# A change to a kernel

A Trainium2 kernel in raw Bass. Each change is traced through the code before it is run; then its result is given, and at the end why.

## The inputs

From the reference program:

~~~python
kernel_name = 'mk_decoder_preln_d1_seqx_r8_6e700e'
~~~

The reference program's inputs, by name, type and shape:

~~~text
x: float32 [2, 512, 128]
ctx_768: float32 [2, 77, 96]
L0_attn_W_qkv: float32 [384, 128]
L0_attn_W_o: float32 [128, 128]
L0_xattn_Wq: float32 [128, 128]
L0_xattn_bq: float32 [128]
L0_xattn_Wk: float32 [96, 128]
L0_xattn_bk: float32 [128]
L0_xattn_Wv: float32 [96, 128]
L0_xattn_bv: float32 [128]
L0_xattn_W1: float32 [128, 256]
L0_xattn_b1: float32 [256]
L0_xattn_W2: float32 [256, 128]
L0_xattn_b2: float32 [128]
L0_ffn_gate_w: float32 [128, 8]
L0_ffn_w1: float32 [8, 128, 512]
L0_ffn_w2: float32 [8, 512, 128]
~~~

## The kernel

This version passes the check below. Parts that the changes do not touch are left out, as marked.

~~~python
from contextlib import ExitStack
import numpy as np
import concourse.bass as bass
from concourse import mybir
F32 = mybir.dt.float32
BF16 = mybir.dt.bfloat16
F32R = mybir.dt.float32r
ALU = mybir.AluOpType
ACT = mybir.ActivationFunctionType
AX = mybir.AxisListType
P = 128
B, S, C, H = 2, 512, 128, 16
HD = C // H
NT = S // P
M, CT = 77, 96
MP = 80
E, CAP, FF = 8, 2 * S // 8, 512
NC = FF // P
G = 4
NG = H // G
SCALE = float(np.float32(HD ** -0.5))
EPS = 1e-5
PARTS = 3
SLOT_ROWS = PARTS * PARTS * HD
ALIBI = SLOT_ROWS
MAXROW = P - 2
VW = 32
def max_units(kind):
    if kind == "cross":
        return [(t, tuple(range(G)), M) for t in range(NT)]
    return ([(3, (h,), 4 * P) for h in range(G)] + [(2, (h,), 3 * P) for h in range(G)]
            + [(1, (0, 1), 2 * P), (1, (2, 3), 2 * P), (0, (0, 1, 2, 3), P)])
def exp_units(kind):
    if kind == "cross":
        return [(S * h, S, [(h, 0, 0, 0)]) for h in range(G)]
    units = []
    for a in (0, 2):
        for h in (a, a + 1):
            units.append((2 * S * h, S, [(h, 0, 0, 0)]))
            units.append((2 * S * h + S, S, [(h, 1, 0, 1), (h, 3, 3 * P, 3)]))
        units.append((2 * S * G + S * (a // 2), S, [(a, 2, 0, 2), (a + 1, 2, 2 * P, 2)]))
    return units
def schedule():
    order = []
    add = order.append
    def step(n, ahead=(), soon=(), later=()):
        kind = KIND(n)
        exp = [("scores", n, i) for i in range(len(exp_units(kind)))]
        mx = [("max", m, i) for m in ahead for i in range(len(max_units(KIND(m))))]
        n_slots = max(len(exp), len(mx))
        chunks = []
        if n not in FIRST:
            chunks = [("values", n - 1, j) for j in range(NT if KIND(n - 1) == "self" else 1)] + [("values_out", n - 1)]
        soon, later = list(soon), list(later)
        lead = 3 if n_slots > 6 else 1
        for i in range(n_slots):
            if i < len(exp):
                add(exp[i])
            for _ in range(-(-len(mx) // (n_slots - i))):
                add(mx.pop(0))
            if i >= 1:
                for _ in range(-(-len(soon) // (n_slots - i))):
                    add(soon.pop(0))
            if not chunks and not soon and later:
                for _ in range(-(-len(later) // (n_slots - i))):
                    add(later.pop(0))
            if chunks and i >= lead + (chunks[0][0] == "values_out"):
                add(chunks.pop(0))
        order.extend(chunks + soon + later)
        for m in ahead:
            add(("negmax", m))
    def out(*groups):
        return [("output", n) for n in groups]
    for m in (0, 1):
        order.extend(("max", m, i) for i in range(len(max_units("self"))))
        add(("negmax", m))
    step(0, [2])
    step(1, [3])
    step(2, [4], out(0))
    step(3, [5], out(1))
    step(4, [6], out(2))
    step(5, [7], out(3) + [("onT", 0), ("residual", 0), ("xnT", 1, 0), ("q2", 0)])
    step(6, [], out(4, 5)[:1], out(5))
    step(7, [8, 9], out(6)[:0], out(6))
    step(8, [10], [], out(7) + [("onT", 1), ("residual", 1), ("xnT", 1, 1), ("q2", 1)])
    step(9, [11], [], out(8))
    step(10, [], [], out(9))
    step(11, [], [], out(10))
    def mlp(b):
        return [("onT", 2 + b), ("hidden", b, 0), ("hidden", b, 1), ("mlp", b), ("xnT", 2, b), ("gate", b)]
    order.extend([("values", 11, 0), ("values_out", 11), ("output", 11)])
    order.extend(mlp(0))
    for m in (12, 13):
        order.extend(("max", m, i) for i in range(len(max_units("cross"))))
        add(("negmax", m))
    top = [("top", 0, r) for r in range(ROUNDS)]
    step(12, [14], [], top[0:4])
    step(13, [15], top[4:8], out(12))
    step(14, [], top[8:12], out(13))
    step(15, [], top[12:16], out(14))
    order.extend([("values", 15, 0), ("values_out", 15), ("output", 15), ("slots", 0)])
    order.extend(mlp(1))
    order.extend([("choose", 0), ("gather", 0), ("turn", 0), ("choose", 1)])
    for k in range(B * E):
        add(("experts_hidden", k))
        if k + 1 == E:
            add(("slots", 1))
            add(("choose", E))
        if k + 1 < B * E:
            add(("gather", k + 1))
            add(("turn", k + 1))
        add(("experts_out", k))
        if k + 2 < B * E and k + 2 != E:
            add(("choose", k + 2))
        if k < E - 1:
            order.extend(("top", 1, r) for r in range(3 * k, min(3 * k + 3, ROUNDS)))
        add(("combine", k))
        if (k + 1) % E == 0:
            add(("finish", k // E))
    return order
GROUPS = [("self", b, g) for b in range(B) for g in range(NG)] + [("cross", b, g) for b in range(B) for g in range(NG)]
NGR = len(GROUPS)
ROUNDS = CAP // 8
FIRST = (0, 12)
def KIND(n):
    return GROUPS[n][0]
MX_FIRST, ST_FIRST = [0], [0]
for _kind, _, _ in GROUPS:
    MX_FIRST.append(MX_FIRST[-1] + len(max_units(_kind)))
    ST_FIRST.append(ST_FIRST[-1] + len(exp_units(_kind)))
def play(handlers):
    for what, *args in schedule():
        if what in handlers:
            handlers[what](*args)
def decoder_block(nc, x, first, ctxw, late, rows, k_fixed, q_fixed, k2_fixed, mw1, mw2, out):
    MXB, STB = 3, 3
    ctx = ExitStack()
    with ctx:
        def sb(name, shape, dt=F32):
            return ctx.enter_context(nc.sbuf_tensor(name, shape, dt))
        def sem(name):
            return ctx.enter_context(nc.semaphore(name))
        def cut(tile, *widths):
            at, res = 0, []
            for w in widths:
                res.append(tile[:, at:at + w])
                at += w
            return res
        ps = [ctx.enter_context(nc.psum_tensor(f"bank{i}", [P, 512], F32)) for i in range(8)]
        mx_banks = [ps[2], ps[3], ps[6]]
        st_banks = [ps[4], ps[5], ps[7]]
        pv_bank, tp_bank = ps[0], ps[1]
# ... lines 153 to 155 left out
        xnT = sb("xnT", [P, B, S])
# ... lines 157 to 183 left out
        nmT = [sb(f"nmT{i}", [2 * G, S], BF16) for i in range(2)]
# ... lines 185 to 187 left out
        onT = sb("onT", [P, S])
# ... lines 189 to 205 left out
        hidden = [prob[0][:, i * S:(i + 1) * S] for i in range(2)]
        xin = [prob[1][:, i * CAP:(i + 1) * CAP] for i in range(2)]
        q_scr = [nc.dram_tensor(f"q_scr{i}", (PARTS, HD * H, S), BF16, kind="Internal").ap() for i in range(2 * B)]
        k_scr = [nc.dram_tensor(f"k_scr{b}", (PARTS, HD * H, S), BF16, kind="Internal").ap() for b in range(B)]
        k2_scr = nc.dram_tensor("k2_scr", (PARTS, HD * H, B * MP), BF16, kind="Internal").ap()
# ... lines 211 to 244 left out
        s_nmT = sem("s_nmT")
# ... lines 246 to 250 left out
        s_oT = sem("s_oT")
# ... lines 252 to 287 left out
        def _(sp):
            def stack_q(i, b):
                sp.wait_ge(s_qparts, i + 1)
                sp.dma_start(q_scr[i].rearrange("p c s -> c p s"), qparts[i % 2][:]).then_inc(s_qscr, 16)
                sp.wait_ge(s_qscr, 16 * (i + 1))
                rows = PARTS * HD
                if i >= B:
                    sp.wait_ge(s_st, ST_FIRST[NG * (b + 1)])
                for p in range(PARTS):
                    src = q_scr[i][p].rearrange("(d h) s -> d (h s)", d=HD).unsqueeze(0).to_broadcast([PARTS, HD, H * S])
                    sp.dma_start(Qs[b][rows * p:rows * p + rows].rearrange("p h s -> p (h s)"), src)\
                        .then_inc(s_qstack[i], 16)
            def stack_k(i, tile, scr, buf, width):
                sp.wait_ge(s_kparts, i + 1)
                sp.dma_start(scr.rearrange("p c s -> c p s"), buf[:, :, 0:width]).then_inc(s_kscr, 16)
                sp.wait_ge(s_kscr, 16 * (i + 1))
                rows = PARTS * HD
                src = scr.rearrange("p (d h) s -> (p d) (h s)", d=HD)
                for r in range(PARTS):
                    sp.dma_start(tile[rows * r:rows * r + rows].rearrange("p h s -> p (h s)"), src)\
                        .then_inc(s_kstack[i], 16)
            xv = x.rearrange("b (t p) c -> p b t c", p=P)
            sp.dma_start(x_sb[:, 0], xv[:, 0]).then_inc(s_x[0], 16)
            sp.dma_start(first_sb[:], first).then_inc(s_first, 16)
            sp.dma_start(x_sb[:, 1], xv[:, 1]).then_inc(s_x[1], 16)
            sp.dma_start(ctxw_sb[:], ctxw).then_inc(s_ctxw, 16)
            sp.dma_start(Ks[0][SLOT_ROWS:P], k_fixed).then_inc(s_fixed[0], 16)
            sp.dma_start(Qs[0][SLOT_ROWS:P], q_fixed).then_inc(s_fixed[0], 16)
            sp.dma_start(late_sb[:], late).then_inc(s_late, 16)
            sp.dma_start(rows_sb[:], rows.partition_broadcast(P)).then_inc(s_late, 16)
            stack_q(0, 0)
            stack_k(0, Ks[0], k_scr[0], kparts[0], S)
            sp.dma_start(Ks[1][SLOT_ROWS:P], k_fixed).then_inc(s_fixed[1], 16)
            sp.dma_start(Qs[1][SLOT_ROWS:P], q_fixed).then_inc(s_fixed[1], 16)
            stack_q(1, 1)
            stack_k(1, Ks[1], k_scr[1], kparts[1], S)
            sp.dma_start(K2s[SLOT_ROWS:P], k2_fixed).then_inc(s_fixed2, 16)
            stack_k(2, K2s, k2_scr, kparts[0], B * MP)
            def negmax(n):
                kind, b, g = GROUPS[n]
                sp.wait_ge(s_nmT, n + 1)
                sp.dma_start(Qs[b][MAXROW:P, G * g:G * g + G], nmT[n % 2][:]).then_inc(s_nmrow[n % 2], 16)
                if n == 2 * NG:
                    sp.wait_ge(s_st, ST_FIRST[B * NG])
                    sp.dma_start(mw1_sb, mw1).then_inc(s_moew, 16)
                    sp.dma_start(mw2_sb, mw2).then_inc(s_moew, 16)
            def finish(b):
                sp.wait_ge(s_fin, b + 1)
                sp.dma_start(out.rearrange("b (t p) c -> p b t c", p=P)[:, b], x_sb[:, b]).then_inc(s_out, 16)
            play({"negmax": negmax, "q2": lambda b: stack_q(B + b, b), "finish": finish})
            sp.wait_ge(s_out, 16 * B)
        @block.gpsimd
        def _(pool):
            links = 0
            def link(ins):
                nonlocal links
                links += 1
                ins.then_inc(s_pool, 1)
                pool.wait_ge(s_pool, links)
            def rstd_of(n, b):
                pool.wait_ge(s_var, n + 1)
                pool.tensor_tensor(rstd[:, NT * b:NT * b + NT], veps[:, NT * b:NT * b + NT], neghalf[:],
                                   ALU.pow).then_inc(s_rstd, 1)
            def split_keys(i, width):
                pool.wait_ge(s_kfull, i + 1)
                if i >= 2:
                    pool.wait_ge(s_kscr, 16 * (i - 1))
                p, f, r = kparts[i % 2], full[1][:, 0:width], rest[1][:, 0:width]
                link(pool.tensor_copy(p[:, 0, 0:width], f))
                link(pool.tensor_tensor(r, f, p[:, 0, 0:width], ALU.subtract))
                link(pool.tensor_copy(p[:, 1, 0:width], r))
                pool.tensor_tensor(p[:, 2, 0:width], r, p[:, 1, 0:width], ALU.subtract).then_inc(s_kparts, 1)
                pool.wait_ge(s_kparts, i + 1)
            link(pool.memset(neghalf[:], -0.5))
            pool.memset(V2s[:], 0.0).then_inc(s_vpad, 1)
            pool.memset(Vs[0][:], 0.0).then_inc(s_vpad, 1)
            rstd_of(0, 0)
            link(pool.memset(maskb[:], 0.0))
            pool.affine_select(out=maskb[:], in_=maskb[:], compare_op=ALU.is_ge, fill=-1e30, base=0,
                               pattern=[[-1, P]], channel_multiplier=1).then_inc(s_const, 1)
            pool.wait_ge(s_vpad, 2)
            pool.memset(V2s[:, :, :, HD:HD + 1], 1.0).then_inc(s_vpad, 1)
            pool.memset(Vs[0][:, :, :, HD:HD + 1], 1.0).then_inc(s_vpad, 1)
            rstd_of(1, 1)
            split_keys(0, S)
            pool.memset(Vs[1][:], 0.0).then_inc(s_vpad, 1)
            pool.wait_ge(s_vpad, 5)
            pool.memset(Vs[1][:, :, :, HD:HD + 1], 1.0).then_inc(s_vpad, 1)
            split_keys(1, S)
            split_keys(2, B * MP)
            link(pool.memset(ones[:], 1.0))
            def scores(n, i):
                if KIND(n) == "cross":
                    return
                at, width, blocks = exp_units("self")[i]
                pool.wait_ge(s_exp, ST_FIRST[n] + i + 1)
                nb = len(blocks)
                if nb == 1:
                    v = prob[n % 2][:, at:at + P].unsqueeze(1)
                else:
                    step = blocks[1][2]
                    v = prob[n % 2][:, at:at + S].rearrange("p (n s) -> p n s", s=P)[:, 0:step // P + 1:step // P, :]
                pool.affine_select(out=v, in_=v, compare_op=ALU.is_ge, fill=0.0, base=0,
                                   pattern=[[0, nb], [1, P]], channel_multiplier=-1).then_inc(s_causal, 1)
            play({"scores": scores,
                  "residual": lambda b: rstd_of(B + b, b),
                  "mlp": lambda b: rstd_of(2 * B + b, b)})
        @block.scalar
        def _(act):
            def copy_xnT(i, b, bank):
                act.wait_ge(s_xnTp, i + 1)
                act.copy(xnT[:, b], bank[:]).then_inc(s_xnT, 1)
            def copy_values(b):
                act.wait_ge(s_vp, b + 1)
                act.wait_ge(s_vpad, 4 + 2 * b)
                act.copy(Vs[b][:, :, :, 0:HD], v_banks[b][:].rearrange("p (t h d) -> p t h d", t=NT, d=HD))\
                    .then_inc(s_v, 1)
            def copy_keys(i, width):
                act.wait_ge(s_kp, i + 1)
                if i >= 1:
                    act.wait_ge(s_kparts, i)
                if i < B:
                    act.copy(full[1][:, 0:width], k_banks[i][:, 0:width]).then_inc(s_kfull, 1)
                else:
                    act.activation(full[1][:, 0:width], k_banks[i][:, 0:width], ACT.Identity, bias=bk_sb[:, 0:1])\
                        .then_inc(s_kfull, 1)
# ... lines 414 to 421 left out
            act.wait_ge(s_late, 32)
            copy_keys(2, B * MP)
            def negmax_out(n):
                act.wait_ge(s_nmTp, n + 1)
                if n >= 2:
                    act.wait_ge(s_nmrow[n % 2], 16 * (n // 2))
                act.copy(nmT[n % 2][:], pv_bank[:].bitcast(BF16)[0:2 * G, 0:S]).then_inc(s_nmT, 1)
            def scores(n, i):
                rows = P if KIND(n) == "self" else M
                at, width, blocks = exp_units(KIND(n))[i]
                seq = ST_FIRST[n] + i
                act.wait_ge(s_st, seq + 1)
                if n >= 2:
                    act.wait_ge(s_pv, n - 1)
                act.activation(prob[n % 2][0:rows, at:at + width], st_banks[seq % STB][0:rows, 0:width],
                               ACT.Exp).then_inc(s_exp, 1)
            def values_out(n):
                act.wait_ge(s_pv, n + 1)
                if n >= 2:
                    act.wait_ge(s_oTp, n - 1)
                act.copy(oT[n % 2][:], pv_bank[:]).then_inc(s_oT, 1)
            def hidden_mlp(b, j):
                act.wait_ge(s_h1p, 2 * b + j + 1)
                act.activation(h1[b][:, j], tp_bank[:], ACT.Relu, bias=b1_sb[:, j:j + 1]).then_inc(s_h1, 1)
            def gate(b):
                act.wait_ge(s_gz, b + 1)
                act.activation(pr[b][:], pr[b][:], ACT.Exp).then_inc(s_gexp, 1)
            def turn(k):
                act.wait_ge(s_turn, k + 1)
                if k >= 2:
                    act.wait_ge(s_comb, k - 1)
                act.copy(scatter[k % 2][:], turn_bank[:].rearrange("p (t s) -> p t s", t=NT)).then_inc(s_scatter, 1)
            def experts_hidden(k):
                act.wait_ge(s_hid, k + 1)
                if k >= 2:
                    act.wait_ge(s_yp, k - 1)
                act.activation(hidden[k % 2], hid_banks[k % 2][:], ACT.Gelu).then_inc(s_gelu, 1)
            def experts_out(k):
                act.wait_ge(s_yp, k + 1)
                act.wait_ge(s_pslot, k + 1)
                if k >= 2:
                    act.wait_ge(s_comb, k - 1)
                act.activation(ys[k % 2][:, 0], y_bank[:, 0:C], ACT.Copy, scale=pslot[k % 2][:, 0:1])\
                    .then_inc(s_yhi, 1)
            play({"negmax": negmax_out, "scores": scores, "values_out": values_out,
                  "xnT": lambda ln, b: copy_xnT(B * ln + b, b, tp_bank), "hidden": hidden_mlp, "gate": gate,
                  "turn": turn, "experts_hidden": experts_hidden, "experts_out": experts_out})
        @block.vector
        def _(dve):
            links = 0
            def link(ins):
                nonlocal links
                links += 1
                ins.then_inc(s_dve, 1)
                dve.wait_ge(s_dve, links)
            def statistics(b):
                for t in range(NT):
                    ins = dve.bn_stats(stats[:, t], x_sb[:, b, t])
                link(ins)
                for t in range(NT):
                    ins = dve.bn_aggr(mv[:, NT * b + t], stats[:, t])
                link(ins)
                dve.tensor_scalar(veps[:, NT * b:NT * b + NT], mv[:, NT * b:NT * b + NT, 1], EPS, None, ALU.add)\
                    .then_inc(s_var, 1)
            def normalise_tokens(n, b):
                dve.wait_ge(s_rstd, n + 1)
                for t in range(NT):
                    i = NT * b + t
                    ins = dve.tensor_scalar(xn[:, b, t], x_sb[:, b, t], mv[:, i, 0:1], rstd[:, i:i + 1],
                                            ALU.subtract, ALU.mult)
                ins.then_inc(s_xn, 1)
                dve.wait_ge(s_xn, n + 1)
            def split_queries(i, bank, bias):
                dve.wait_ge(s_qp, i + 1)
                p, f, r = qparts[i % 2], full[0][:], rest[0][:]
                if i >= 2:
                    dve.wait_ge(s_qscr, 16 * (i - 1))
                dve.tensor_scalar(f, bank[:], bias, SCALE, ALU.add, ALU.mult).then_inc(s_qfull, 1)
                dve.wait_ge(s_qfull, i + 1)
                link(dve.tensor_copy(p[:, 0], f))
                link(dve.tensor_tensor(r, f, p[:, 0], ALU.subtract))
                link(dve.tensor_copy(p[:, 1], r))
                dve.tensor_tensor(p[:, 2], r, p[:, 1], ALU.subtract).then_inc(s_qparts, 1)
# ... lines 505 to 516 left out
            for b in range(B):
                v = V2s[:, b, :, 0:HD]
                dve.tensor_tensor(v, v, bv_sb.rearrange("p (h d) -> p h d", d=HD), ALU.add).then_inc(s_v2, 1)
            def maxima(n, i):
                t, heads, keys = max_units(KIND(n))[i]
                seq = MX_FIRST[n] + i
                dve.wait_ge(s_mx, seq + 1)
                bank = mx_banks[seq % MXB][:, 0:len(heads) * keys].rearrange("p (h k) -> p h k", k=keys)
                dve.tensor_reduce(nmax[n % 2][:, t, heads[0]:heads[0] + len(heads)], bank, AX.X, ALU.max,
                                  negate=True).then_inc(s_mxfree, 1)
            def negmax(n):
                dve.wait_ge(s_mxfree, MX_FIRST[n + 1])
                if n >= 2:
                    dve.wait_ge(s_nmTp, n - 1)
                link(dve.tensor_copy(nmp[n % 2][:, :, 0, :], nmax[n % 2][:]))
                dve.tensor_tensor(nmp[n % 2][:, :, 1, :], nmax[n % 2][:], nmp[n % 2][:, :, 0, :], ALU.subtract)\
                    .then_inc(s_nmp, 1)
            def output(n):
                kind, b, g = GROUPS[n]
                dve.wait_ge(s_oTp, n + 1)
                tp = tp_bank[:].rearrange("p (t h w) -> p t h w", t=NT, w=VW)
                link(dve.reciprocal(rden[:], tp[:, :, :, HD]))
                w = G * HD
                o = on[b][:, :, w * g:w * g + w].rearrange("p t (h d) -> p t h d", d=HD)
                dve.tensor_tensor(o, tp[:, :, :, 0:HD], rden[:].unsqueeze(3).to_broadcast([P, NT, G, HD]),
                                  ALU.mult).then_inc(s_on, 1)
                dve.wait_ge(s_on, n + 1)
            def copy_onT(i):
                dve.wait_ge(s_onTp, i + 1)
                dve.tensor_copy(onT[:], tp_bank[:]).then_inc(s_onT, 1)
            def add_residual(i, b):
                dve.wait_ge(s_resp, i + 1)
                xb = x_sb[:, b].rearrange("p t c -> p (t c)")
                dve.tensor_tensor(xb, tp_bank[:], xb, ALU.add).then_inc(s_res, 1)
                dve.wait_ge(s_res, i + 1)
                if i >= B:
                    link(dve.tensor_tensor(x_sb[:, b], x_sb[:, b], b2_sb.unsqueeze(1).to_broadcast([P, NT, C]),
                                           ALU.add))
                statistics(b)
                normalise_tokens(B + i, b)
            def split_tokens(ln, b):
                if ln < 2:
                    return
                link(dve.tensor_copy(xns[b][:, 0], xn[:, b]))
                dve.tensor_tensor(xns[b][:, 1], xn[:, b], xns[b][:, 0], ALU.subtract).then_inc(s_xns, 1)
            def gate(b):
                dve.wait_ge(s_gate, b + 1)
                z = tp_bank[:, 0:NT * E].rearrange("p (n e) -> p n e", e=E)
                link(dve.tensor_reduce(gmax[:], z, AX.X, ALU.max))
                dve.tensor_tensor(pr[b][:], z, gmax[:].unsqueeze(2).to_broadcast([P, NT, E]), ALU.subtract)\
                    .then_inc(s_gz, 1)
                dve.wait_ge(s_gexp, b + 1)
                link(dve.tensor_reduce(gsum[:], pr[b][:], AX.X, ALU.add))
                link(dve.reciprocal(gsum[:], gsum[:]))
                dve.tensor_tensor(pr[b][:], pr[b][:], gsum[:].unsqueeze(2).to_broadcast([P, NT, E]), ALU.mult)\
                    .then_inc(s_pr, 1)
                dve.wait_ge(s_pr, b + 1)
                link(dve.tensor_copy(prs[b][:, :, :, 0], pr[b][:]))
                dve.tensor_tensor(prs[b][:, :, :, 1], pr[b][:], prs[b][:, :, :, 0], ALU.subtract).then_inc(s_prs, 1)
                dve.wait_ge(s_prT, b + 1)
                dve.tensor_copy(work[b], tp_bank[0:E, :]).then_inc(s_work, 1)
                dve.wait_ge(s_work, b + 1)
            def top(b, r):
                link(dve.max(top8[:], work[b]))
                link(dve.match_replace(work[b], top8[:], work[b], -1.0))
            def slots(b):
                link(dve.tensor_scalar(sel[b], work[b], 0.0, None, ALU.is_lt))
                link(dve.tensor_tensor_scan(slot[b], sel[b], ones[:], 0.0, ALU.add, ALU.mult))
                dve.tensor_tensor(slot[b], slot[b], sel[b], ALU.mult).then_inc(s_slot, 1)
                dve.wait_ge(s_slotT, b + 1)
                dve.tensor_copy(slT[b][:], tp_bank[:, 0:NT * E].rearrange("p (t n) -> p t n", t=NT)).then_inc(s_slT, 1)
                dve.wait_ge(s_slT, b + 1)
            def choose(k):
                b, e = divmod(k, E)
                if k >= 2:
                    dve.wait_ge(s_turn, k - 1)
                dve.tensor_tensor(onehot[k % 2][:], iota_sb.unsqueeze(1).to_broadcast([P, NT, CAP]),
                                  slT[b][:, :, e:e + 1].to_broadcast([P, NT, CAP]), ALU.is_equal)\
                    .then_inc(s_onehot, 1)
            def gather(k):
                dve.wait_ge(s_gather, k + 1)
                if k >= 2:
                    dve.wait_ge(s_hid, k - 1)
                bank = gather_banks[k % 2]
                dve.tensor_copy(xin[k % 2], bank[:, 0:CAP]).then_inc(s_xin, 1)
                if k >= 2:
                    dve.wait_ge(s_y, k - 1)
                dve.tensor_reduce(pslot[k % 2][:], bank[:, CAP:CAP + 2], AX.X, ALU.add).then_inc(s_pslot, 1)
            def experts_out(k):
                dve.wait_ge(s_yhi, k + 1)
                dve.wait_ge(s_pslot, k + 1)
                dve.scalar_tensor_tensor(ys[k % 2][:, 1], y_bank[:, 0:C], pslot[k % 2][:, 0:1], ys[k % 2][:, 0],
                                         ALU.mult, ALU.subtract).then_inc(s_y, 1)
            def finish(b):
                dve.wait_ge(s_comb, E * (b + 1))
                xb = x_sb[:, b].rearrange("p t c -> p (t c)")
                dve.tensor_tensor(xb, comb_bank[:], xb, ALU.add).then_inc(s_fin, 1)
            play({"max": maxima, "negmax": negmax, "output": output, "onT": copy_onT,
                  "residual": lambda b: add_residual(b, b), "mlp": lambda b: add_residual(B + b, b),
                  "q2": lambda b: split_queries(B + b, tp_bank, bq_sb[:, 0:1]),
                  "xnT": split_tokens, "gate": gate, "top": top, "slots": slots, "choose": choose,
                  "gather": gather, "experts_out": experts_out, "finish": finish})
        @block.tensor
        def _(pe):
            def transposed(bank, tiles):
                for t in range(NT):
                    src = tiles(t)
                    ins = pe.transpose(bank[0:src.shape[1], t * P:t * P + P], src, ident_sb)
                return ins
            pe.wait_ge(s_first, 16)
            for b in range(B):
                pe.wait_ge(s_xn, b + 1)
                transposed(ps[2 + b], lambda t: xn[:, b, t]).then_inc(s_xnTp, 1)
                pe.wait_ge(s_xnT, b + 1)
                pe.matmul(k_banks[b][:], wqkvT_sb[:, C:2 * C], xnT[:, b], start=True, stop=True).then_inc(s_kp, 1)
                pe.matmul(q_banks[b][:], wqkvT_sb[:, 0:C], xnT[:, b], start=True, stop=True).then_inc(s_qp, 1)
                for t in range(NT):
                    ins = pe.matmul(v_banks[b][:, t * C:(t + 1) * C], xnT[:, b, t * P:(t + 1) * P],
# ... lines 635 to 650 left out
            def operands(n):
                kind, b, g = GROUPS[n]
                if kind == "self":
                    return Qs[b][:, G * g:G * g + G], Ks[b][:, G * g:G * g + G]
                return Qs[b][:, G * g:G * g + G], K2s[:, G * g:G * g + G, MP * b:MP * b + M]
            def max_scores(n, i):
                kind, b, g = GROUPS[n]
                q, k = operands(n)
# ... lines 659 to 672 left out
                for j, h in enumerate(heads):
                    ins = pe.matmul(bank[:, j * keys:(j + 1) * keys], q[0:MAXROW, h, t * P:(t + 1) * P],
                                    k[0:MAXROW, h, 0:keys], start=(j == 0), stop=(kind == "cross"),
                                    skip_group_check=True)
                    if kind == "self":
                        ins = pe.matmul(bank[:, (j + 1) * keys - P:(j + 1) * keys], identb[:], maskb[:],
                                        start=False, stop=True, skip_group_check=True)
                ins.then_inc(s_mx, 1)
            def negmax(n):
                if n >= 2:
                    pe.wait_ge(s_oT, pv_issued)
                    pe.wait_ge(s_nmT, n)
                elif n == 1:
                    pe.wait_ge(s_nmT, n)
                pe.wait_ge(s_nmp, n + 1)
                for t in range(NT):
                    ins = pe.transpose(pv_bank[:].bitcast(BF16)[0:2 * G, t * P:(t + 1) * P],
                                       nmp[n % 2][:, t].rearrange("p i h -> p (i h)"), identb[:])
                ins.then_inc(s_nmTp, 1)
            def scores(n, i):
                kind, b, g = GROUPS[n]
                q, k = operands(n)
                at, width, blocks = exp_units(kind)[i]
                seq = ST_FIRST[n] + i
                if i == 0:
                    pe.wait_ge(s_nmrow[n % 2], 16 * (n // 2 + 1))
                if seq >= STB:
                    pe.wait_ge(s_exp, seq - STB + 1)
                for m, (h, j, col, qt) in enumerate(blocks):
                    rows, keys = (P, k[:, h, j * P:(j + 1) * P]) if kind == "self" else (M, k[:, h, :])
                    ins = pe.matmul(st_banks[seq % STB][0:rows, col:col + S - qt * P], keys, q[:, h, qt * P:S],
                                    start=(m == 0), stop=True, skip_group_check=True)
                ins.then_inc(s_st, 1)
            pv_issued = 0
            def values(n, j):
                nonlocal pv_issued
                kind, b, g = GROUPS[n]
                if j == 0:
                    if kind == "self":
                        pe.wait_ge(s_causal, ST_FIRST[n + 1])
                    else:
                        pe.wait_ge(s_exp, ST_FIRST[n + 1])
                        pe.wait_ge(s_v2, B)
                    if n > 0:
                        pe.wait_ge(s_oT, n)
                    pe.wait_ge(s_nmT, nm_issued)
                last = NT - 1 if kind == "self" else 0
                for h, at, qt in sorted((h, at + col, qt) for at, _, bl in exp_units(kind) for h, jj, col, qt in bl
                                        if jj == j):
                    v, rows = (Vs[b][:, j, G * g + h, :], P) if kind == "self" else (V2s[:, b, G * g + h, :], M)
                    ins = pe.matmul(pv_bank[VW * h:VW * h + VW, qt * P:S], v,
                                    prob[n % 2][0:rows, at:at + S - qt * P], start=(j == 0), stop=(j == last),
                                    tile_position=(0, VW * h), skip_group_check=True)
                if j == last:
                    ins.then_inc(s_pv, 1)
                    pv_issued = n + 1
            nm_issued = 0
            def negmax_counted(n):
                nonlocal nm_issued
                negmax(n)
                nm_issued = n + 1
            tp_user = None
            def take_tp(user):
                nonlocal tp_user
                if tp_user:
                    pe.wait_ge(*tp_user)
                tp_user = user
            def output(n):
                pe.wait_ge(s_oT, n + 1)
                take_tp((s_on, n + 1))
                transposed(tp_bank, lambda t: oT[n % 2][:, t * P:(t + 1) * P]).then_inc(s_oTp, 1)
            def turn_on(i):
                pe.wait_ge(s_on, NG * (i + 1))
                take_tp((s_onT, i + 1))
                transposed(tp_bank, lambda t: on[i % B][:, t]).then_inc(s_onTp, 1)
            def residual(b):
                pe.wait_ge(s_late, 32)
                pe.wait_ge(s_onT, b + 1)
                take_tp((s_res, b + 1))
                for t in range(NT):
                    ins = pe.matmul(tp_bank[:, t * C:(t + 1) * C], onT[:, t * P:(t + 1) * P], woT_sb, start=True,
                                    stop=True)
                ins.then_inc(s_resp, 1)
            def turn_xn(ln, b):
                i = B * ln + b
                pe.wait_ge(s_xn, i + 1)
                take_tp((s_xnT, i + 1))
                transposed(tp_bank, lambda t: xn[:, b, t]).then_inc(s_xnTp, 1)
            def q2(b):
                pe.wait_ge(s_xnT, B + b + 1)
                take_tp((s_qfull, B + b + 1))
                pe.matmul(tp_bank[:], wq_sb, xnT[:, b], start=True, stop=True).then_inc(s_qp, 1)
            def hidden_mlp(b, j):
                pe.wait_ge(s_onT, B + b + 1)
                take_tp((s_h1, 2 * b + j + 1))
                pe.matmul(tp_bank[:], w1_sb[:, j * C:(j + 1) * C], onT[:], start=True, stop=True).then_inc(s_h1p, 1)
            def mlp(b):
                pe.wait_ge(s_h1, 2 * b + 2)
                take_tp((s_res, B + b + 1))
                for t in range(NT):
                    for j in range(2):
                        ins = pe.matmul(tp_bank[:, t * C:(t + 1) * C], h1[b][:, j, t * P:(t + 1) * P],
                                        w2_sb[:, j * C:(j + 1) * C], start=(j == 0), stop=(j == 1),
                                        skip_group_check=True)
                ins.then_inc(s_resp, 1)
            def gate(b):
                pe.wait_ge(s_xnT, 2 * B + b + 1)
                take_tp((s_gz, b + 1))
                for t in range(NT):
                    ins = pe.matmul(tp_bank[:, t * E:(t + 1) * E], xnT[:, b, t * P:(t + 1) * P], gw_sb, start=True,
                                    stop=True)
                ins.then_inc(s_gate, 1)
                pe.wait_ge(s_pr, b + 1)
                take_tp((s_work, b + 1))
                transposed(tp_bank, lambda t: pr[b][:, t]).then_inc(s_prT, 1)
            def slots(b):
                pe.wait_ge(s_slot, b + 1)
                take_tp((s_slT, b + 1))
                for t in range(NT):
                    ins = pe.transpose(tp_bank[:, t * E:(t + 1) * E], slot[b][:, t * P:(t + 1) * P],
                                       ident_sb[0:E, 0:E])
                ins.then_inc(s_slotT, 1)
            def gather(k):
                b, e = divmod(k, E)
                pe.wait_ge(s_onehot, k + 1)
# ... lines 798 to 809 left out
                ins.then_inc(s_gather, 1)
            def turn(k):
                if k >= 1:
                    pe.wait_ge(s_scatter, k)
                transposed(turn_bank, lambda t: onehot[k % 2][:, t].bitcast(F32)).then_inc(s_turn, 1)
            def experts_hidden(k):
                b, e = divmod(k, E)
                if k == 0:
# ... lines 818 to 824 left out
                ins.then_inc(s_hid, 1)
            def experts_out(k):
                b, e = divmod(k, E)
                pe.wait_ge(s_gelu, k + 1)
                if k >= 1:
                    pe.wait_ge(s_y, k)
                for c in range(NC):
                    ins = pe.matmul(y_bank[:, 0:C], hidden[k % 2][:, c * CAP:(c + 1) * CAP], mw2_sb[:, e, c],
                                    start=(c == 0), stop=(c == NC - 1))
                ins.then_inc(s_yp, 1)
            def combine(k):
                b, e = divmod(k, E)
                pe.wait_ge(s_y, k + 1)
                pe.wait_ge(s_scatter, k + 1)
                if e == 0 and b:
                    pe.wait_ge(s_fin, b)
                for t in range(NT):
                    for i in range(2):
                        ins = pe.matmul(comb_bank[:, t * C:(t + 1) * C], scatter[k % 2][:, t], ys[k % 2][:, i],
                                        start=(e == 0 and t == 0 and i == 0), stop=(e == E - 1 and i == 1),
                                        skip_group_check=True)
                ins.then_inc(s_comb, 1)
            play({"max": max_scores, "negmax": negmax_counted, "scores": scores, "values": values, "output": output,
                  "onT": turn_on, "residual": residual, "xnT": turn_xn, "q2": q2, "hidden": hidden_mlp, "mlp": mlp,
                  "gate": gate, "slots": slots, "gather": gather, "turn": turn, "experts_hidden": experts_hidden,
                  "experts_out": experts_out, "combine": combine})
def bf16_parts(v):
    out = []
    for _ in range(PARTS):
        hi = (v.view(np.uint32) & np.uint32(0xFFFF0000)).view(np.float32)
        out.append((hi.view(np.uint32) >> 16).astype(np.uint16))
        v = (v - hi).astype(np.float32)
    return np.stack(out)
def fixed_rows(rows, width):
    out = np.zeros((P - SLOT_ROWS, H, width), np.uint16)
    for row, bits in rows:
        out[row - SLOT_ROWS] = bits
    return out
def shape_constants():
    slopes = np.float32([(2.0 ** -0.5) ** (i + 1) for i in range(H)])
    alibi = bf16_parts(np.ascontiguousarray(-(slopes[:, None] * np.arange(S, dtype=np.float32)[None, :])))
    one = np.uint16(0x3F80)
    return {
        "k_fixed": fixed_rows([(ALIBI + i, alibi[i]) for i in range(PARTS)] + [(MAXROW, one), (MAXROW + 1, one)], S),
        "q_fixed": fixed_rows([(ALIBI + i, one) for i in range(PARTS)], S),
        "k2_fixed": fixed_rows([(MAXROW, one), (MAXROW + 1, one)], B * MP),
    }
def kernel(x, ctx_768, L0_attn_W_qkv, L0_attn_W_o, L0_xattn_Wq, L0_xattn_bq, L0_xattn_Wk, L0_xattn_bk,
# ... lines 873 to 877 left out
    def channel_first(w):
        return w.reshape(w.shape[0], H, HD).transpose(0, 2, 1).reshape(w.shape[0], C)
# ... lines 880 to 900 left out
    for name, v in data.items():
        v = np.ascontiguousarray(v)
        arrays[f"in_{name}"] = v
        t = nc.dram_tensor(f"in_{name}", v.shape, mybir.dt.from_np(v.dtype), kind="ExternalInput").ap()
        args[name] = t.bitcast(BF16) if v.dtype == np.uint16 else t
    out = nc.dram_tensor("out", (B, S, C), F32, kind="ExternalOutput").ap()
# ... lines 907 to 910 left out
~~~

## The check

Each version is built for the chip and then run in the instruction-level simulator with its race detector on. The run must end, and the outputs must be finite and agree with the reference within bounds. A version can fail by a data race, a semaphore race, a deadlock, NaN or inf, wrong values, a read of memory that it has not written, or a refusal by the build. The simulator fills memory that was never written with NaN and refuses most reads of bytes that still belong to an earlier tile. The race detector takes semaphore waits and drains, with what follows from them, as order. Queue order serves between TensorE's matmuls and transposes, except in the row-tile case below; on another engine it does not order a compute instruction's write after an earlier compute instruction's read, whatever the distance. It also counts as data races, when nothing orders them, two engines on one PSUM bank and 32-partition quadrant, reads included; two matmuls from different row tiles of one tiling mode into one bank and quadrant; and two Pool instructions in which different Q7 cores both read or both write the same 16 partitions, the cores being counted from each operand's start partition. A wait on an engine's compute instruction covers its earlier compute instructions. Most reads of SBUF or PSUM bytes last written under another tensor's name are refused, padding included.

## Change 1, to the kernel above

~~~diff
--- before.py
+++ after.py
@@ -40,84 +40,80 @@
             units.append((2 * S * h + S, S, [(h, 1, 0, 1), (h, 3, 3 * P, 3)]))
         units.append((2 * S * G + S * (a // 2), S, [(a, 2, 0, 2), (a + 1, 2, 2 * P, 2)]))
     return units
+def together(*streams):
+    clocks, places, merged = [0.0] * len(streams), [0] * len(streams), []
+    while any(p < len(st) for p, st in zip(places, streams)):
+        _, i = min((c, i) for i, c in enumerate(clocks) if places[i] < len(streams[i]))
+        weight, entry = streams[i][places[i]]
+        merged.append((weight, entry))
+        clocks[i] += weight
+        places[i] += 1
+    return merged
 def schedule():
-    order = []
-    add = order.append
-    def step(n, ahead=(), soon=(), later=()):
-        kind = KIND(n)
-        exp = [("scores", n, i) for i in range(len(exp_units(kind)))]
+    def maxima(n):
+        return [(0.6, ("max", n, i)) for i in range(len(max_units(KIND(n))))] + [(1.0, ("negmax", n)), (0, ("negrow", n))]
+    def finish(n):
+        return [(0.9, ("values", n, j)) for j in range(NT if KIND(n) == "self" else 1)] \
+            + [(0.6, ("values_out", n)), (1.2, ("output", n))]
+    def step(n, ahead=()):
+        entries = []
+        add = entries.append
+        exp = [("scores", n, i) for i in range(len(exp_units(KIND(n))))]
         mx = [("max", m, i) for m in ahead for i in range(len(max_units(KIND(m))))]
         n_slots = max(len(exp), len(mx))
-        chunks = []
-        if n not in FIRST:
-            chunks = [("values", n - 1, j) for j in range(NT if KIND(n - 1) == "self" else 1)] + [("values_out", n - 1)]
-        soon, later = list(soon), list(later)
-        lead = 3 if n_slots > 6 else 1
+        chunks = [entry for _, entry in finish(n - 1)] if n not in FIRST else []
         for i in range(n_slots):
             if i < len(exp):
-                add(exp[i])
+                add((W_SLOT, exp[i]))
             for _ in range(-(-len(mx) // (n_slots - i))):
-                add(mx.pop(0))
-            if i >= 1:
-                for _ in range(-(-len(soon) // (n_slots - i))):
-                    add(soon.pop(0))
-            if not chunks and not soon and later:
-                for _ in range(-(-len(later) // (n_slots - i))):
-                    add(later.pop(0))
-            if chunks and i >= lead + (chunks[0][0] == "values_out"):
-                add(chunks.pop(0))
-        order.extend(chunks + soon + later)
-        for m in ahead:
-            add(("negmax", m))
-    def out(*groups):
-        return [("output", n) for n in groups]
-    for m in (0, 1):
-        order.extend(("max", m, i) for i in range(len(max_units("self"))))
-        add(("negmax", m))
-    step(0, [2])
-    step(1, [3])
-    step(2, [4], out(0))
-    step(3, [5], out(1))
-    step(4, [6], out(2))
-    step(5, [7], out(3) + [("onT", 0), ("residual", 0), ("xnT", 1, 0), ("q2", 0)])
-    step(6, [], out(4, 5)[:1], out(5))
-    step(7, [8, 9], out(6)[:0], out(6))
-    step(8, [10], [], out(7) + [("onT", 1), ("residual", 1), ("xnT", 1, 1), ("q2", 1)])
-    step(9, [11], [], out(8))
-    step(10, [], [], out(9))
-    step(11, [], [], out(10))
+                add((0 if i < len(exp) else W_SLOT, mx.pop(0)))
+                m, last = entries[-1][1][1:]
+                if last == len(max_units(KIND(m))) - 1:
+                    add((0, ("negmax", m)))
+                    pending.append((m, i))
+            if pending and (pending[0][1] + 2 == i or pending[0][1] > i >= 1):
+                add((0, ("negrow", pending.pop(0)[0])))
+            if chunks and i >= (3 if n_slots > 6 else 1):
+                add((0, chunks.pop(0)))
+        entries.extend((W_SLOT / 2, c) for c in chunks)
+        return entries
+    pending = []
+    W_SLOT = 0.85
+    def tail(b):
+        return [(1.6, ("onT", b)), (2.4, ("residual", b)), (2.0, ("norm", b)), (1.8, ("xnT", 1, b)), (4, ("q2", b))]
     def mlp(b):
-        return [("onT", 2 + b), ("hidden", b, 0), ("hidden", b, 1), ("mlp", b), ("xnT", 2, b), ("gate", b)]
-    order.extend([("values", 11, 0), ("values_out", 11), ("output", 11)])
-    order.extend(mlp(0))
-    for m in (12, 13):
-        order.extend(("max", m, i) for i in range(len(max_units("cross"))))
-        add(("negmax", m))
-    top = [("top", 0, r) for r in range(ROUNDS)]
-    step(12, [14], [], top[0:4])
-    step(13, [15], top[4:8], out(12))
-    step(14, [], top[8:12], out(13))
-    step(15, [], top[12:16], out(14))
-    order.extend([("values", 15, 0), ("values_out", 15), ("output", 15), ("slots", 0)])
-    order.extend(mlp(1))
-    order.extend([("choose", 0), ("gather", 0), ("turn", 0), ("choose", 1)])
-    for k in range(B * E):
-        add(("experts_hidden", k))
-        if k + 1 == E:
-            add(("slots", 1))
-            add(("choose", E))
-        if k + 1 < B * E:
-            add(("gather", k + 1))
-            add(("turn", k + 1))
-        add(("experts_out", k))
-        if k + 2 < B * E and k + 2 != E:
-            add(("choose", k + 2))
-        if k < E - 1:
-            order.extend(("top", 1, r) for r in range(3 * k, min(3 * k + 3, ROUNDS)))
-        add(("combine", k))
-        if (k + 1) % E == 0:
-            add(("finish", k // E))
-    return order
+        return [(1.6, ("onT", B + b)), (1.8, ("hidden", b, 0)), (1.8, ("hidden", b, 1)), (3.4, ("mlp", b)),
+                (2.0, ("norm", B + b)), (1.8, ("xnT", 2, b)), (2.2, ("gate", b)), (1.2, ("probs", b)),
+                (1.5, ("choice", b))]
+    def selection(b):
+        return [(1.4, ("top", b, r)) for r in range(ROUNDS)] + [(1.6, ("slots", b)), (1, ("slotsT", b))]
+    def experts(b):
+        first, last = b * E, (b + 1) * E
+        entries = [("choose", first), ("gather", first), ("turn", first), ("choose", first + 1)]
+        for k in range(first, last):
+            entries.append(("experts_hidden", k))
+            if k + 1 < last:
+                entries.append(("gather", k + 1))
+            if k > first:
+                entries.append(("combine", k - 1))
+            entries.append(("experts_out", k))
+            if k + 1 < last:
+                entries.append(("turn", k + 1))
+            if k + 2 < last:
+                entries.append(("choose", k + 2))
+        entries += [("combine", last - 1), ("finish", b)]
+        return [(W_EXPERT / 6, entry) for entry in entries]
+    W_EXPERT = 4.0
+    order = maxima(0) + maxima(1)
+    order += step(0, [2]) + step(1, [3]) + step(2, [4]) + step(3, [5]) + step(4, [6])
+    order += together(step(5, [7]) + step(6) + step(7, [8, 9]), tail(0))
+    order += step(8, [10])
+    order += together(step(9, [11]) + step(10) + step(11) + finish(11), tail(1))
+    order += together(maxima(12) + maxima(13) + step(12, [14]) + step(13, [15]) + step(14) + step(15) + finish(15)
+                      + mlp(1), mlp(0) + selection(0))
+    order += together(experts(0), selection(1))
+    order += experts(1)
+    return [entry for _, entry in order]
 GROUPS = [("self", b, g) for b in range(B) for g in range(NG)] + [("cross", b, g) for b in range(B) for g in range(NG)]
 NGR = len(GROUPS)
 ROUNDS = CAP // 8
@@ -327,14 +323,14 @@
                 kind, b, g = GROUPS[n]
                 sp.wait_ge(s_nmT, n + 1)
                 sp.dma_start(Qs[b][MAXROW:P, G * g:G * g + G], nmT[n % 2][:]).then_inc(s_nmrow[n % 2], 16)
-                if n == 2 * NG:
+                if n == B * NG:
                     sp.wait_ge(s_st, ST_FIRST[B * NG])
                     sp.dma_start(mw1_sb, mw1).then_inc(s_moew, 16)
                     sp.dma_start(mw2_sb, mw2).then_inc(s_moew, 16)
             def finish(b):
                 sp.wait_ge(s_fin, b + 1)
                 sp.dma_start(out.rearrange("b (t p) c -> p b t c", p=P)[:, b], x_sb[:, b]).then_inc(s_out, 16)
-            play({"negmax": negmax, "q2": lambda b: stack_q(B + b, b), "finish": finish})
+            play({"negrow": negmax, "q2": lambda b: stack_q(B + b, b), "finish": finish})
             sp.wait_ge(s_out, 16 * B)
         @block.gpsimd
         def _(pool):
@@ -390,8 +386,7 @@
                 pool.affine_select(out=v, in_=v, compare_op=ALU.is_ge, fill=0.0, base=0,
                                    pattern=[[0, nb], [1, P]], channel_multiplier=-1).then_inc(s_causal, 1)
             play({"scores": scores,
-                  "residual": lambda b: rstd_of(B + b, b),
-                  "mlp": lambda b: rstd_of(2 * B + b, b)})
+                  "norm": lambda i: rstd_of(B + i, i % B)})
         @block.scalar
         def _(act):
             def copy_xnT(i, b, bank):
@@ -425,7 +420,7 @@
                 act.wait_ge(s_nmTp, n + 1)
                 if n >= 2:
                     act.wait_ge(s_nmrow[n % 2], 16 * (n // 2))
-                act.copy(nmT[n % 2][:], pv_bank[:].bitcast(BF16)[0:2 * G, 0:S]).then_inc(s_nmT, 1)
+                act.copy(nmT[n % 2][:], tp_bank[:].bitcast(BF16)[0:2 * G, 0:S]).then_inc(s_nmT, 1)
             def scores(n, i):
                 rows = P if KIND(n) == "self" else M
                 at, width, blocks = exp_units(KIND(n))[i]
@@ -463,7 +458,7 @@
                     act.wait_ge(s_comb, k - 1)
                 act.activation(ys[k % 2][:, 0], y_bank[:, 0:C], ACT.Copy, scale=pslot[k % 2][:, 0:1])\
                     .then_inc(s_yhi, 1)
-            play({"negmax": negmax_out, "scores": scores, "values_out": values_out,
+            play({"negrow": negmax_out, "scores": scores, "values_out": values_out,
                   "xnT": lambda ln, b: copy_xnT(B * ln + b, b, tp_bank), "hidden": hidden_mlp, "gate": gate,
                   "turn": turn, "experts_hidden": experts_hidden, "experts_out": experts_out})
         @block.vector
@@ -553,7 +548,6 @@
                     link(dve.tensor_tensor(x_sb[:, b], x_sb[:, b], b2_sb.unsqueeze(1).to_broadcast([P, NT, C]),
                                            ALU.add))
                 statistics(b)
-                normalise_tokens(B + i, b)
             def split_tokens(ln, b):
                 if ln < 2:
                     return
@@ -565,12 +559,14 @@
                 link(dve.tensor_reduce(gmax[:], z, AX.X, ALU.max))
                 dve.tensor_tensor(pr[b][:], z, gmax[:].unsqueeze(2).to_broadcast([P, NT, E]), ALU.subtract)\
                     .then_inc(s_gz, 1)
+            def probs(b):
                 dve.wait_ge(s_gexp, b + 1)
                 link(dve.tensor_reduce(gsum[:], pr[b][:], AX.X, ALU.add))
                 link(dve.reciprocal(gsum[:], gsum[:]))
                 dve.tensor_tensor(pr[b][:], pr[b][:], gsum[:].unsqueeze(2).to_broadcast([P, NT, E]), ALU.mult)\
                     .then_inc(s_pr, 1)
                 dve.wait_ge(s_pr, b + 1)
+            def choice(b):
                 link(dve.tensor_copy(prs[b][:, :, :, 0], pr[b][:]))
                 dve.tensor_tensor(prs[b][:, :, :, 1], pr[b][:], prs[b][:, :, :, 0], ALU.subtract).then_inc(s_prs, 1)
                 dve.wait_ge(s_prT, b + 1)
@@ -583,6 +579,7 @@
                 link(dve.tensor_scalar(sel[b], work[b], 0.0, None, ALU.is_lt))
                 link(dve.tensor_tensor_scan(slot[b], sel[b], ones[:], 0.0, ALU.add, ALU.mult))
                 dve.tensor_tensor(slot[b], slot[b], sel[b], ALU.mult).then_inc(s_slot, 1)
+            def slotsT(b):
                 dve.wait_ge(s_slotT, b + 1)
                 dve.tensor_copy(slT[b][:], tp_bank[:, 0:NT * E].rearrange("p (t n) -> p t n", t=NT)).then_inc(s_slT, 1)
                 dve.wait_ge(s_slT, b + 1)
@@ -614,7 +611,8 @@
             play({"max": maxima, "negmax": negmax, "output": output, "onT": copy_onT,
                   "residual": lambda b: add_residual(b, b), "mlp": lambda b: add_residual(B + b, b),
                   "q2": lambda b: split_queries(B + b, tp_bank, bq_sb[:, 0:1]),
-                  "xnT": split_tokens, "gate": gate, "top": top, "slots": slots, "choose": choose,
+                  "norm": lambda i: normalise_tokens(B + i, i % B), "xnT": split_tokens, "gate": gate, "probs": probs,
+                  "choice": choice, "top": top, "slots": slots, "slotsT": slotsT, "choose": choose,
                   "gather": gather, "experts_out": experts_out, "finish": finish})
         @block.tensor
         def _(pe):
@@ -679,14 +677,10 @@
                                         start=False, stop=True, skip_group_check=True)
                 ins.then_inc(s_mx, 1)
             def negmax(n):
-                if n >= 2:
-                    pe.wait_ge(s_oT, pv_issued)
-                    pe.wait_ge(s_nmT, n)
-                elif n == 1:
-                    pe.wait_ge(s_nmT, n)
                 pe.wait_ge(s_nmp, n + 1)
-                for t in range(NT):
-                    ins = pe.transpose(pv_bank[:].bitcast(BF16)[0:2 * G, t * P:(t + 1) * P],
+                take_tp((s_nmT, n + 1))
+                for t in range(NT):
+                    ins = pe.transpose(tp_bank[:].bitcast(BF16)[0:2 * G, t * P:(t + 1) * P],
                                        nmp[n % 2][:, t].rearrange("p i h -> p (i h)"), identb[:])
                 ins.then_inc(s_nmTp, 1)
             def scores(n, i):
@@ -703,9 +697,7 @@
                     ins = pe.matmul(st_banks[seq % STB][0:rows, col:col + S - qt * P], keys, q[:, h, qt * P:S],
                                     start=(m == 0), stop=True, skip_group_check=True)
                 ins.then_inc(s_st, 1)
-            pv_issued = 0
             def values(n, j):
-                nonlocal pv_issued
                 kind, b, g = GROUPS[n]
                 if j == 0:
                     if kind == "self":
@@ -715,7 +707,6 @@
                         pe.wait_ge(s_v2, B)
                     if n > 0:
                         pe.wait_ge(s_oT, n)
-                    pe.wait_ge(s_nmT, nm_issued)
                 last = NT - 1 if kind == "self" else 0
                 for h, at, qt in sorted((h, at + col, qt) for at, _, bl in exp_units(kind) for h, jj, col, qt in bl
                                         if jj == j):
@@ -725,12 +716,6 @@
                                     tile_position=(0, VW * h), skip_group_check=True)
                 if j == last:
                     ins.then_inc(s_pv, 1)
-                    pv_issued = n + 1
-            nm_issued = 0
-            def negmax_counted(n):
-                nonlocal nm_issued
-                negmax(n)
-                nm_issued = n + 1
             tp_user = None
             def take_tp(user):
                 nonlocal tp_user
@@ -782,6 +767,7 @@
                     ins = pe.matmul(tp_bank[:, t * E:(t + 1) * E], xnT[:, b, t * P:(t + 1) * P], gw_sb, start=True,
                                     stop=True)
                 ins.then_inc(s_gate, 1)
+            def choice(b):
                 pe.wait_ge(s_pr, b + 1)
                 take_tp((s_work, b + 1))
                 transposed(tp_bank, lambda t: pr[b][:, t]).then_inc(s_prT, 1)
@@ -844,9 +830,9 @@
                                         start=(e == 0 and t == 0 and i == 0), stop=(e == E - 1 and i == 1),
                                         skip_group_check=True)
                 ins.then_inc(s_comb, 1)
-            play({"max": max_scores, "negmax": negmax_counted, "scores": scores, "values": values, "output": output,
+            play({"max": max_scores, "negrow": negmax, "scores": scores, "values": values, "output": output,
                   "onT": turn_on, "residual": residual, "xnT": turn_xn, "q2": q2, "hidden": hidden_mlp, "mlp": mlp,
-                  "gate": gate, "slots": slots, "gather": gather, "turn": turn, "experts_hidden": experts_hidden,
+                  "gate": gate, "choice": choice, "slotsT": slots, "gather": gather, "turn": turn, "experts_hidden": experts_hidden,
                   "experts_out": experts_out, "combine": combine})
 def bf16_parts(v):
     out = []
~~~

### Trace

1. The diff, hunk by hunk.
- `schedule()`: rebuilt from weighted streams merged by `together`. New entries are `negrow`, `norm`, `probs`, `choice` and `slotsT`, and the expert order changes.
- SP: `n == B * NG` (still 8); its `negmax` runs at `negrow`.
- Pool: `rstd_of` runs at `norm`.
- ACT: `nmT` is copied from `tp_bank` (ps[1]) instead of `pv_bank` (ps[0]), at `negrow`.
- DVE: `normalise_tokens` leaves `add_residual`; `gate` splits into gate, probs and choice; `slots` splits off `slotsT`.
- PE: the row-max transpose goes to `tp_bank` under `take_tp((s_nmT, n + 1))`. The waits on `s_oT, pv_issued` and `s_nmT, nm_issued` go. `gate` is split.

2. Sizes. NG = 4, so there are 16 groups: 0..7 self, 8..15 cross. Self has 10 exp units and 11 max units; cross has 4 and 4. Every engine plays the same list, so a wait can cycle only if it names a later entry, or if waits cycle within one entry.

3. Does each `negrow` n precede `scores(n, 0)`, which waits `s_nmrow[n % 2]`? In `step(0, [2])`, n_slots is 11; the last max falls at i = 10 and pending holds (2, 10). Step 1 at i = 1 meets `10 > 1 >= 1` and emits negrow 2, before step 2. Likewise negrow 7 comes in step 6. `step(7, [8, 9])` has 10 slots and 8 max units: group 8 ends at i = 3 and group 9 at i = 7, so `+ 2 == i` emits them at i = 5 and i = 9. Step 8 leaves (10, 3), emitted in step 9 at i = 1; 11 comes in step 10, 14 in step 13, 15 in step 14. Groups 0, 1, 12 and 13 come from `maxima`. None is lost.

4. Does q2(0) precede max 8? In `tail(0)` q2 is taken at clock 1.6+2.4+2.0+1.8 = 7.8. Stream A spends 9.35 on step 5 and 8.5 on step 6, so max (8, 0) comes near 18.7. Yes. `tail(0)` starts after output(3), emitted in step 4, which satisfies `s_on, 4`. For `tail(1)`, output(7) is appended at the end of step 8, and q2(1) is inside the merge that ends before `maxima(12)`. `stack_q` waits for ST_FIRST[4] and ST_FIRST[8], both of earlier steps.

5. SP blocks in negrow 8 on `s_st, ST_FIRST[B * NG]`, yet that entry is now inside step 7, before scores (7, 5..9). Can PE be stuck on SP meanwhile? The remaining scores of group 7 wait only `s_exp`. Negrow 9 on ACT waits `s_nmrow[1] >= 64`, whose fourth DMA is negrow 7, already issued. Max 9 depends on the earlier q2. PE reaches scores (7, 9), SP resumes, and no cycle exists. What `mw1_sb` overlays is left out, but its `s_st` wait remains.

6. Tp-bank ownership. Each user names its final reader, among them negrow `s_nmT` (ACT), output `s_on` (DVE), gate `s_gz`, choice `s_work`, slots `s_slT`, q2 `s_qfull`, hidden `s_h1`. Each reader belongs to the same entry, and `take_tp` waits for it before the next write. Multi-read users link their first read. That closes bank collisions once the first owner is set. The transposes write eight partitions of 512 bf16, even runs at an aligned start, which the Trainium skill's PSUM page says land correctly.

7. The first `take_tp` has no owner to wait for, and negrow 0 is now the first tp user. Could a prologue reader of ps[1] still be active? `s_nmp >= 1` follows DVE's own prologue. The prologue's bank assignments and some ACT and PE lines are left out, so this stays unproved; no printed line shows a conflict.

8. The removed pv waits. Under that name, `pv_bank` is now written only by values and read by `values_out`. values(n) keeps `pe.wait_ge(s_oT, n)`. values(0) waits `s_causal`, whose Pool producer waited `s_exp`, which follows ACT's whole prologue; that also covers `Vs`. The dropped waits guarded only the old sharing.

9. nmp, nmT and Qs rows. DVE negmax(n) waits `s_nmTp >= n - 1`; for n = 10 that is nine transposes, with negrow 8 in step 7. ACT waits the DMA of n - 2 before rewriting `nmT[n % 2]`, so two DMAs never share one semaphore in flight. For `nmax`, maxima(2) follows negmax(1), whose `link` covers negmax(0)'s last read. Negrow 8 rewriting rows read by scores(0) is ordered by `s_nmT`, which follows PE's earlier reads. Closed.

10. Attention buffers. ACT scores(n) waits `s_pv >= n - 1`. For n = 13 that is 12, from values(11) in `finish(11)`, before step 12. `values_out(n)` waits `s_oTp >= n - 1`, i.e. output(n - 2), earlier. Self finish has six chunks at i = 3..8; cross has three at i = 1..3.

11. Normalisation. Residual does statistics and raises `s_var`; norm on Pool waits `s_var >= n + 1`, and DVE waits `s_rstd`. For i = 0..3, n is 2..5, and values stay in order. x_sb[b] and mv are not rewritten in between. xnT(2, b) needs `s_xn` 5 or 6, raised by norm(2) or norm(3). The `ones` memset is linked before Pool's later `s_rstd` increments, so slots is covered.

12. Do mlp(0) and mlp(1) interleave and break the counters? Stream A before mlp(1): 6.8 + 13.6 + 2.7 = 23.1. mlp(0) totals 17.3, so it ends first. Single `onT`: copy 3 waits `s_onTp >= 4`, behind PE's hidden reads. DVE probs waits `s_gexp` from ACT's gate; PE choice waits `s_pr` from probs, and DVE choice waits `s_prT`. No cycle. selection(0) finishes its slotsT before experts(0). Overlays of `work`, `sel` and `slot` are left out, so an alias cannot be judged.

13. Expert loop: hidden k, gather k+1, combine k-1, out k, turn k+1, choose k+2.
- At k = 0, gather 1 needs `s_onehot` 2, from choose 1 emitted before the loop.
- At k = 3, gather 4 on DVE waits `s_hid >= 3` and `s_y >= 3`, from hidden(2) and out(2). Out 3 waits `s_comb >= 2`, combine(1). Turn 4 waits `s_comb >= 3`, combine(2), just emitted. Choose 5 waits `s_turn >= 4`, turn(3), which also covers gather(3)'s read of `onehot[1]`.
- At k = 7, combine 7 and finish 0 follow the loop. Combine 8 waits `s_fin >= 1`, raised earlier; gather 8 needs slT[1] from selection(1), in the previous merge.
`scatter`, `ys`, `xin` and `pslot` keep their guards. Parts of gather and experts_hidden are left out.

14. Python side. `step` uses `pending` and `W_SLOT` only when called, after both exist; `take_tp` is bound before `play` runs. Every entry with a wait has a handler on its producing engine: PE has `negrow`, `choice`, `slotsT`; DVE has `norm`, `probs`, `choice`, `slotsT`; ACT and SP have `negrow`.

15. Weighing. No fault is established: all counters name earlier entries or acyclic work inside one, except the `s_st` wait in negrow 8, which step 5 found closes no cycle. The riskiest new access is the row-max transpose into `tp_bank`; `take_tp((s_nmT, n + 1))` closes it after the first trip, and the first trip rests partly on prologue lines not printed. If that assumption failed, a bank race would be met first. The forecast is a pass.

Verdict before the run: it passes the check (chance of passing: 77 in 100).

### Result

The version passed the check.

## Why change 1 passed

A near version deadlocked:

~~~text
DeadlockException: Deadlock detected!
simulate(): machine quiescent with 14 timeline(s) still parked — deadlock:
  Core 0: ACT waits for PE, PE waits for SP, SP waits for ACT.
  Core 0: ACT is stuck at I-654 (EventSemaphore, just before kernel.py:431): s_st (Sem144) is 80 and must be >= 81. PE I-2791 (Matmult, kernel.py:697) would add 1, but comes 1 instruction after I-2790, where PE is stuck; 31 more instructions would add to it.
  Core 0: PE is stuck at I-2790 (EventSemaphore, just before kernel.py:697): s_nmrow0 (Sem142) is 64 and must be >= 80. SP I-117 (DMACopy, kernel.py:325) would add
~~~

From that version to this one:

~~~diff
--- before.py
+++ after.py
@@ -68,13 +68,13 @@
             for _ in range(-(-len(mx) // (n_slots - i))):
                 add((0 if i < len(exp) else W_SLOT, mx.pop(0)))
-            if i == 1 and pending:
-                entries.extend((0, ("negrow", m)) for m in pending)
-                del pending[:]
+                m, last = entries[-1][1][1:]
+                if last == len(max_units(KIND(m))) - 1:
+                    add((0, ("negmax", m)))
+                    pending.append((m, i))
+            if pending and (pending[0][1] + 2 == i or pending[0][1] > i >= 1):
+                add((0, ("negrow", pending.pop(0)[0])))
             if chunks and i >= (3 if n_slots > 6 else 1):
                 add((0, chunks.pop(0)))
         entries.extend((W_SLOT / 2, c) for c in chunks)
-        for m in ahead:
-            add((0, ("negmax", m)))
-            pending.append(m)
         return entries
     pending = []
~~~

The easiest break is list order. Every engine plays one schedule, and PE's `scores(n, 0)` waits `pe.wait_ge(s_nmrow[n % 2], 16 * (n // 2 + 1))`, so `negrow` n must stand earlier in it. Only `step(7, [8, 9])` prepares the maxima of the very next group.

In the near version `if i == 1 and pending` put negrow 8 in step 8 at i = 1, after `("scores", 8, 0)` at i = 0. The message fits. `s_nmrow0` is 64, four DMAs (groups 0, 2, 4, 6), and group 8 needs 80. PE stops there, before its own negrow 8. ACT waits for `s_st` 81, the first of group 8's four increments (ST_FIRST[8] = 80) and of the 32 that groups 8 to 15 still owe, before its `negrow`. SP's DMA is likely parked on `sp.wait_ge(s_nmT, n + 1)`. The rule comes from code and message: a wait whose producer chain stands later on the blocked queues never ends.

Here `negmax` follows its last max unit, and `pending[0][1] + 2 == i` emits negrow 8 at i = 5 and negrow 9 at i = 9 of step 7. `pending[0][1] > i >= 1` carries late ones into the next step. The moved transpose is kept safe by `take_tp((s_nmT, n + 1))`.

On a chip. No chip run of this version is shown, and a pass in the simulator leaves that open.

The trace in hindsight. The forecast was right. Step 3 decided it: it placed each `negrow` before its scores, with negrow 8 at i = 5 and negrow 9 at i = 9.

Step 5 is false in "before scores (7, 5..9)": the loop adds `exp[i]` first, so scores (7, 5) precedes negrow 8 and only (7, 6..9) follow. Its acyclic finding stands.

Step 10 is false for group 7 in "six chunks at i = 3..8": step 8 has four slots, so three chunks come at i = 1..3 and three after the loop.

Steps 5, 7, 12 and 13 met left-out lines. The pass settles, for the simulator only, the first `take_tp` without an owner and the unseen overlays.

To carry over. When one schedule list drives every engine's queue, check for each group that the entry producing its row-max DMA precedes the first scores entry waiting on it, above all where a step prepares the very next group.
